# A change to a kernel

A Trainium2 kernel in raw Bass. Each change is traced through the code before it is run; then its result is given, and at the end why.

## The inputs

From the reference program:

~~~python
kernel_name = 'mk_gnn_resnorm_d2_gnn_r8_bf14f5'
~~~

The reference program's inputs, by name, type and shape:

~~~text
x: float32 [1250, 512]
src: int32 [21250]
dst: int32 [21250]
edge_attr_4: float32 [21250, 4]
L0_gnn_Ws_self: float32 [3, 512, 512]
L0_gnn_Ws_neigh: float32 [3, 512, 512]
L0_gnn_bs: float32 [3, 512]
L1_gnn_mesh_nfeat: float32 [40962, 512]
L1_gnn_emb_W0: float32 [4, 512]
L1_gnn_emb_b0: float32 [512]
L1_gnn_emb_W1: float32 [512, 512]
L1_gnn_emb_b1: float32 [512]
L1_gnn_emb_g: float32 [512]
L1_gnn_emb_b: float32 [512]
L1_gnn_edge_W0: float32 [1536, 512]
L1_gnn_edge_b0: float32 [512]
L1_gnn_edge_W1: float32 [512, 512]
L1_gnn_edge_b1: float32 [512]
L1_gnn_edge_g: float32 [512]
L1_gnn_edge_beta: float32 [512]
L1_gnn_node_W0: float32 [1024, 512]
L1_gnn_node_b0: float32 [512]
L1_gnn_node_W1: float32 [512, 512]
L1_gnn_node_b1: float32 [512]
L1_gnn_node_g: float32 [512]
L1_gnn_node_beta: float32 [512]
~~~

## The kernel

This version passes the check below. Parts that the changes do not touch are left out, as marked.

~~~python
from contextlib import ExitStack
import concourse.bass as bass
from concourse import mybir
F32 = mybir.dt.float32
F32R = mybir.dt.float32r
BF16 = mybir.dt.bfloat16
I32 = mybir.dt.int32
I16 = mybir.dt.int16
ALU = mybir.AluOpType
ACT = mybir.ActivationFunctionType
AX = mybir.AxisListType
ds = bass.ds
P = 128
N = 1250
E = 21250
D = 512
A4 = 4
KC = D // P
NB = 10
NPB = N // NB
EP, EC = 125, E // 125
# ... lines 22 to 24 left out
STK = 32
EPS = 1e-5
SCAT = 17
GROUP = 4
GROUPS = TILES // GROUP
assert TILES % GROUP == 0 and EC % (2 * SCAT) == 0 and NPB * NB == N and EP * EC == E
def product(pe, out, lhs, rhs, chunks):
    for i, k in enumerate(chunks):
        pe.matmul(out, lhs[0](k), rhs[0](k), start=(i == 0), stop=False, skip_group_check=True)
        pe.matmul(out, lhs[0](k), rhs[1](k), start=False, stop=False, skip_group_check=True)
        last = pe.matmul(out, lhs[1](k), rhs[0](k), start=False, stop=(i == len(chunks) - 1),
                         skip_group_check=True)
# ... lines 37 to 39 left out
        self.engine, self.sem, self.n = engine, sem, 0
# ... lines 41 to 44 left out
def rows(vector):
    return vector.rearrange("(a n) -> a n", a=1)
def columns(vector):
    return vector.rearrange("(k p) -> p k", p=P)
def chunked(matrix):
    return matrix.rearrange("(k p) n -> p k n", p=P)
def phase_a(nc, ctx, t, scratch, keep):
# ... lines 52 to 58 stand in the diff
    dst_f, bucket, where, part = (sb(n, [EP, EC]) for n in ("dst_f", "bucket", "where", "part"))
    zero = sb("zero", [EP, EC])
    mask, scan = sb("mask", [EP, NB, EC]), sb("scan", [EP, NB, EC])
    totals, offset = sb("totals", [EP, NB]), sb("offset", [EP, NB])
# ... lines 63 to 69 left out
    before, ones = sb("before", [P, P]), sb("ones", [P, P])
# ... lines 71 to 100 left out
        sem(n) for n in ("centred", "turned", "turned_out", "gains_ok", "bias_mm", "cols_ok"))
# ... lines 102 to 109 left out
    matrices = [("square1", w1t[0], w1t[0]), ("fold_edge", w1gt[0], w0a), ("square2", w1t[1], w1t[1]),
                ("fold_node1", w1gt[0], wnb), ("fold_node2", w1gt[1], wnb)]
    vectors = [("lin1", cols[0][:, 0], w1t[0]), ("fold_edge_b", cols[0][:, 1], w0a), ("lin2", cols[1][:, 0], w1t[1]),
# ... lines 113 to 118 stand in the diff
        sp.dma_start(dst_i[:], t["dst"].rearrange("(p j) -> p j", p=EP)).then_inc(edges_in, 16)
        sp.dma_start(src_i[:], t["src"].rearrange("(p j) -> p j", p=EP)).then_inc(edges_in, 16)
        sp.dma_start(attr_in[:], t["edge_attr_4"].rearrange("(p j) a -> p (j a)", p=EP)).then_inc(edges_in, 16)
        sp.wait_ge(dve_const, 3)
        sp.dma_start(scratch["records"].rearrange("(p t) f -> p (t f)", p=P), pads[:]).then_inc(pads_out, 16)
        sp.dma_start(w1[0][:], chunked(t["L1_gnn_emb_W1"])).then_inc(weights_in, 16)
        sp.dma_start(w1[1][:], chunked(t["L1_gnn_edge_W1"])).then_inc(weights_in, 16)
        sp.dma_start(w0a[:], chunked(t["L1_gnn_edge_W0"][0:D, :])).then_inc(weights_in, 16)
        sp.dma_start(w0b[:], chunked(t["L1_gnn_edge_W0"][D:2 * D, :])).then_inc(weights_in, 16)
        sp.dma_start(wnb[:], chunked(t["L1_gnn_node_W0"][D:2 * D, :])).then_inc(weights_in, 16)
        for i, names in enumerate((("emb_b1", "emb_g", "emb_b"), ("edge_b1", "edge_g", "edge_beta"))):
            for j, name in enumerate(names):
# ... lines 131 to 134 left out
        for j in range(NJ):
            name, i = matrices[j // KC][0], j % KC
            sp.wait_ge(job_out_ok, j + 1)
            sp.dma_start(scratch[name][i * P:(i + 1) * P, :], jobs_out[j % 2][:]).then_inc(job_out[j % 2], 16)
        for r in range(len(vectors)):
            sp.wait_ge(row_out_ok, r + 1)
            sp.dma_start(rows(scratch[vectors[r][0]]), rows_out[r % 2][:]).then_inc(job_out[r % 2], 16)
        with sp.Fori(0, NB // 2 - 1) as i:
# ... lines 143 to 145 left out
            for u in range(2):
                sp.wait_ge(mesh_ok, 2 * i + u + 1)
                sp.dma_start(scratch["mesh_table"][ds((2 * i + u) * NPB, NPB), :], mesh_out[u][:]).then_inc(mesh_stored[u], 16)
        for u in range(2):
            n = NB - 2 + u
            sp.wait_ge(mesh_ok, n + 1)
            sp.dma_start(scratch["mesh_table"][n * NPB:(n + 1) * NPB, :], mesh_out[u][:]).then_inc(mesh_stored[u], 16)
        for u in range(2):
            sp.wait_ge(scattered[u], 16 * EC // 2)
        sp.dma_start(recs[:], scratch["records"].rearrange("(p t) f -> p t f", p=P)).then_inc(recs_in, 16)
# ... lines 156 to 159 left out
    def _(pool):
# ... lines 161 to 167 left out
        pool.affine_select(out=k["ident"][:], in_=k["ident"][:], compare_op=ALU.not_equal, fill=1.0, base=0,
# ... lines 169 to 171 left out
        def stage(u, j, fixed):
# ... lines 173 to 181 left out
            for c in range(SCAT):
                pool.indirect_dma_start(scratch["records"], bass.IndirectOffsetOnAxis(ap=stage_row[u][:, c:c + 1], axis=0),
# ... lines 184 to 192 left out
    def _(dve):
        chain = Chain(dve, dve_chain)
        dve.memset(k["ident"][:], 0.0).then_inc(dve_const, 1)
# ... lines 196 to 225 left out
        chain.after(dve.tensor_scalar(counts[:], bank[1][:, 0:NB], float(P - 1), None, ALU.add))
# ... lines 227 to 230 left out
        chain.after(dve.tensor_tensor_scan(out=ends[:], data0=tiles_f[:], data1=k["zeros"][:, 0:NB],
                                           initial=0.0, op0=ALU.add, op1=ALU.add))
        chain.after(dve.tensor_tensor(starts[:], ends[:], tiles_f[:], ALU.subtract))
        chain.after(dve.tensor_scalar(offset[:], starts[0:EP, :], float(P), -1.0, ALU.mult, ALU.add))
        chain.after(dve.tensor_tensor(offset[:], offset[:], bank[0][0:EP, 0:NB], ALU.add))
        for c in range(NB):
            to = where if c == 0 else part
            chain.after(dve.scalar_tensor_tensor(out=to[:], in0=scan[:, c, :], scalar=offset[:, c:c + 1], in1=mask[:, c, :],
                                                 op0=ALU.add, op1=ALU.mult))
            if c:
                chain.after(dve.tensor_tensor(where[:], where[:], part[:], ALU.add))
# ... lines 242 to 244 left out
        chain.after(dve.scalar_tensor_tensor(out=row_i[:], in0=slot_lo[:], scalar=float(TILES), in1=slot_hi[:],
                                             op0=ALU.mult, op1=ALU.add))
# ... lines 247 to 254 left out
        chain.after(dve.tensor_tensor(tile_step[:], tile_bucket[:, 1:], tile_bucket[:, :TILES], ALU.subtract))
        chain.after(dve.scalar_tensor_tensor(out=tile_flag[:], in0=tile_bucket[:, :TILES], scalar=1.0, in1=tile_step[:],
                                             op0=ALU.add, op1=ALU.mult))
# ... lines 258 to 287 left out
        dve.tensor_scalar(k["floor"][:], bank[3][:, 0:2], 1.0 / D, EPS, ALU.mult, ALU.add).then_inc(dve_const, 1)
        def mesh_copy(n, u, fixed):
# ... lines 290 to 292 left out
            dve.tensor_copy(mesh_out[u][:], bank[6 + u][0:NPB, :]).then_inc(mesh_ok, 1)
# ... lines 294 to 312 left out
    def _(act):
# ... lines 314 to 326 left out
        for r in range(len(vectors)):
            act.wait_ge(job_mm, NJ + r + 1)
            act.wait_ge(job_out[r % 2], 16 * (NJ // 2) + 16 * (r // 2))
            act.activation(rows_out[r % 2][:], bank[r % 2][0:1, :], ACT.Copy).then_inc(row_out_ok, 1)
        def mesh_copy(n, u, fixed):
# ... lines 332 to 334 left out
            act.activation(mesh_t[u][:, :, 0:NPB],
                           bank[4 + u][:].rearrange("p (k n) -> p k n", k=KC)[:, :, 0:NPB], ACT.Copy).then_inc(mesh_t_ok, 1)
# ... lines 337 to 342 left out
        for c in range(NB):
# ... lines 344 to 350 left out
            act.activation(k["degree"][:, c:c + 1], bank[3][:, 0:1], ACT.Copy).then_inc(counts_copied, 1)
            if c < NB - 1:
# ... lines 353 to 355 left out
                act.activation(bank[3][:, 0:2], zeros16[:, 0:2], ACT.Copy).then_inc(wiped, 1)
    @block.tensor
    def _(pe):
# ... lines 359 to 362 left out
        pe.matmul(bank[1][:, 0:NB], ones[0:EP, :], totals[:], start=True, stop=True).then_inc(totals_mm, 1)
        pe.wait_ge(centred, 3)
        pe.matmul(bank[2][:, 0:2], ones[:], bsum[:], start=True, stop=True).then_inc(bias_mm, 1)
# ... lines 366 to 373 left out
        for i in range(2):
            for c in range(KC):
                last = pe.matmul(bank[3][:, i:i + 1], ones[:], cols[i][:, 3, c:c + 1], start=(c == 0), stop=(c == KC - 1),
                                 skip_group_check=True)
# ... lines 378 to 426 left out
        def count(n, u, fixed):
# ... lines 428 to 433 left out
            pe.matmul(bank[3][:, 0:2], hot_dst[u][:], ones16[:], start=False, stop=False,
                      skip_group_check=True).then_inc(count_mm, 1)
# ... lines 436 to 442 left out
def need(engine, sem, value):
    if not isinstance(value, int) or value > 0:
        engine.wait_ge(sem, value)
# ... lines 446 to 455 left out
def phase_b(nc, ctx, t, scratch, keep):
    def sb(name, shape, dt=F32):
        return ctx.enter_context(nc.sbuf_tensor("b_" + name, shape, dt))
    def sem(name):
        return ctx.enter_context(nc.semaphore("b_" + name))
    bank = [ctx.enter_context(nc.psum_tensor(f"b_bank{i}", [P, 512], F32)) for i in range(8)]
    turn_bank, self_bank, neigh_bank, sum_bank = bank[0:2], bank[2:4], bank[4:6], bank[6:8]
# ... lines 463 to 467 left out
    bias = [sb(f"bias{i}", [NPB, D]) for i in range(2)]
# ... lines 469 to 478 left out
    stats = [sb(f"stats{i}", [NPB, 6]) for i in range(2)]
    moments = [sb(f"moments{i}", [NPB, 2]) for i in range(2)]
    dev = [sb(f"dev{i}", [NPB, 2]) for i in range(2)]
    k = keep
    h_in, w_in, bias_in = sem("h_in"), sem("w_in"), sem("bias_in")
    w_split, split_step, bias_free, chain_sem = sem("w_split"), sem("split_step"), sem("bias_free"), sem("chain")
    degree_ok, hc_ok, turned, ht_hi_ok, ht_lo_ok, prod_mm = (
        sem(n) for n in ("degree_ok", "hc_ok", "turned", "ht_hi_ok", "ht_lo_ok", "prod_mm"))
    self_ok, u_hi_ok, u_lo_ok = sem("self_ok"), sem("u_hi_ok"), sem("u_lo_ok")
    a_hi_ok, a_lo_ok, sum_mm, mixed_ok, h_ok = (sem(n) for n in ("a_hi_ok", "a_lo_ok", "sum_mm", "mixed_ok", "h_ok"))
# ... lines 489 to 503 left out
    def _(sp):
        sp.dma_start(h[:], t["x"].rearrange("(b p) d -> p b d", p=NPB)).then_inc(h_in, 16)
        for q in range(PASSES):
            if q:
                sp.wait_ge(w_split, q)
            for i in range(2):
                sp.dma_start(w[i][:], chunked(weights[q][i])).then_inc(w_in, 16)
            if q < LAYERS:
                if q:
                    sp.wait_ge(self_ok, NB * q)
                sp.dma_start(bias[0][:], rows(t["L0_gnn_bs"][q]).broadcast_to([NPB, D])).then_inc(bias_in, 16)
        sp.wait_ge(self_ok, NB * LAYERS)
        sp.dma_start(bias[0][:], rows(t["L1_gnn_node_b0"]).broadcast_to([NPB, D])).then_inc(bias_in, 16)
        sp.dma_start(bias[1][:], rows(t["L1_gnn_edge_b0"]).broadcast_to([NPB, D])).then_inc(bias_in, 16)
        sp.dma_start(bias2[:], rows(scratch["edge_shift"]).broadcast_to([NPB, D])).then_inc(bias_in, 16)
        def residual(i):
# ... lines 520 to 523 left out
            for u in range(2):
                n = 2 * i + u
                sp.wait_ge(out_ok, n + 1)
                sp.dma_start(node_rows(scratch["x1"], n), out[u][:, 0, :]).then_inc(x1_stored[u], 16)
        pairs(sp, residual)
        def results(i):
            for u in range(2):
                n = 2 * i + u
                sp.wait_ge(u_lo_ok, NB * LAYERS + n + 1)
                sp.dma_start(node_rows(scratch["node_own"], n), out[u][:, 0, :]).then_inc(stored[u], 16)
                sp.dma_start(node_rows(scratch["dst_table"], n), out[u][:, 1, :]).then_inc(stored[u], 16)
# ... lines 535 to 539 left out
    def _(pool):
        for q in range(PASSES):
# ... lines 542 to 547 left out
            pool.tensor_tensor(w_lo[1][:], w[1][:], w_hi[1][:].bitcast(F32), ALU.subtract).then_inc(w_split, 1)
        def deviation(i):
            for u in range(2):
# ... lines 551 to 553 left out
                pool.tensor_tensor(dev[u][:, 1:2], dev[u][:, 0:1], k["half"][0:NPB, :], ALU.pow).then_inc(dev_ok, 1)
        pairs(pool, deviation)
    @block.vector
    def _(dve):
# ... lines 558 to 560 left out
        def low(g, u):
            dve.wait_ge(ht_hi_ok, g + 1)
            need(dve, prod_mm, g - 1)
            dve.tensor_tensor(ht_lo[u][:, :, 0:NPB], spread(turn_bank[u]), ht_hi[u][:, :, 0:NPB].bitcast(F32),
                              ALU.subtract).then_inc(ht_lo_ok, 1)
        for q in range(PASSES):
            def evacuate(i, q=q):
                for u in range(2):
# ... lines 569 to 573 left out
                    if q < LAYERS:
                        dve.tensor_tensor(tile_of(h, n), self_bank[u][0:NPB, :], bias[0][:], ALU.add).then_inc(self_ok, 1)
                        dve.wait_ge(u_hi_ok, g + 1)
                        dve.tensor_tensor(tile_of(u_lo, n), neigh_bank[u][0:NPB, :], tile_of(u_hi, n).bitcast(F32),
                                          ALU.subtract).then_inc(u_lo_ok, 1)
                    else:
# ... lines 580 to 583 left out
                        dve.tensor_tensor(out[u][:, 0, :], self_bank[u][0:NPB, :], bias[0][:], ALU.add)
                        dve.tensor_tensor(out[u][:, 1, :], neigh_bank[u][0:NPB, :], bias[1][:], ALU.add).then_inc(u_lo_ok, 1)
            dve.wait_ge(bias_in, 16 * (q + 1) if q < LAYERS else 16 * (q + 3))
            if q == LAYERS:
                chain.after(dve.tensor_tensor(bias[1][:], bias[1][:], bias2[:], ALU.add))
# ... lines 589 to 592 left out
            def mix(i, q=q):
                for u in range(2):
# ... lines 595 to 597 left out
                    need(dve, sum_mm, g - 1)
                    dve.tensor_tensor(a_lo[u][:], tile_of(k["adj"], n)[0:NPB, :], a_hi[u][:].bitcast(F32),
                                      ALU.subtract).then_inc(a_lo_ok, 1)
                for u in range(2):
# ... lines 602 to 604 left out
                    if q < LAYERS - 1:
                        need(dve, h_ok, g - 1)
# ... lines 607 to 615 left out
                for u in range(2):
                    dve.wait_ge(res_ok, 2 * i + u + 1)
                    dve.bn_stats(stats[u][:], mixed[u][:]).then_inc(stats_ok, 1)
                for u in range(2):
                    dve.wait_ge(stats_ok, 2 * i + u + 1)
                    dve.sem_inc(tick, 1)
                    dve.bn_aggr(moments[u][:], stats[u][:]).then_inc(moments_ok, 1)
                for u in range(2):
                    dve.wait_ge(moments_ok, 2 * i + u + 1)
                    dve.tensor_scalar(dev[u][:, 0:1], moments[u][:, 1:2], EPS, None, ALU.add).then_inc(var_ok, 1)
                for u in range(2):
# ... lines 627 to 630 left out
                    dve.tensor_scalar(tile_of(h, n), mixed[u][:], moments[u][:, 0:1], dev[u][:, 1:2],
                                      ALU.subtract, ALU.mult).then_inc(h_ok, 1)
                    dve.tensor_scalar(out[u][:, 0, :], mixed[u][:], moments[u][:, 0:1], dev[u][:, 1:2],
                                      ALU.subtract, ALU.mult).then_inc(out_ok, 1)
            pairs(dve, mix)
    @block.scalar
    def _(act):
        def copy_h(q, n, u):
            g = NB * q + n
            if q:
                act.wait_ge(h_ok, NB * (q - 1) + n + 1)
            need(act, turned, g - 1)
            act.activation(hc[u][:], tile_of(h, n), ACT.Copy).then_inc(hc_ok, 1)
        def high(g, u):
            act.wait_ge(turned, g + 1)
            need(act, prod_mm, g - 1)
            act.activation(ht_hi[u][:, :, 0:NPB], spread(turn_bank[u]), ACT.Copy).then_inc(ht_hi_ok, 1)
        act.wait_ge(h_in, 16)
        for q in range(PASSES):
            def evacuate(i, q=q):
                for u in range(2):
# ... lines 652 to 656 left out
                    if q < LAYERS:
                        act.wait_ge(prod_mm, g + 1)
                        act.activation(tile_of(u_hi, n), neigh_bank[u][0:NPB, :], ACT.Copy).then_inc(u_hi_ok, 1)
# ... lines 660 to 664 left out
            def rectify(i, q=q):
                for u in range(2):
                    n = 2 * i + u
                    g = NB * q + n
                    need(act, sum_mm, g - 1)
                    act.activation(a_hi[u][:], tile_of(k["adj"], n)[0:NPB, :], ACT.Copy).then_inc(a_hi_ok, 1)
                if q < LAYERS - 1:
                    for u in range(2):
                        n = 2 * i + u
                        act.wait_ge(mixed_ok, NB * q + n + 1)
                        act.activation(tile_of(h, n), mixed[u][:], ACT.Relu).then_inc(h_ok, 1)
            pairs(act, rectify)
    @block.tensor
    def _(pe):
        def turn(g, u):
            pe.wait_ge(hc_ok, g + 1)
            need(pe, ht_lo_ok, g - 1)
            for c in range(KC):
                last = pe.transpose(turn_bank[u][:, c * P:c * P + NPB], hc[u][:, c * P:(c + 1) * P], k["ident"][0:NPB, 0:NPB])
            last.then_inc(turned, 1)
        for q in range(PASSES):
            def multiply(i, q=q):
                for u in range(2):
# ... lines 688 to 692 left out
                    if q < LAYERS:
                        need(pe, self_ok, g - 1)
                    need(pe, u_lo_ok, g - 1)
# ... lines 696 to 705 left out
            def add_up(i, q=q):
                for u in range(2):
                    g = NB * q + 2 * i + u
                    pe.wait_ge(a_lo_ok, g + 1)
                    need(pe, mixed_ok, g - 1)
# ... lines 711 to 714 left out
def phase_c(nc, ctx, t, scratch, keep):
    def sb(name, shape, dt=F32):
        return ctx.enter_context(nc.sbuf_tensor("c_" + name, shape, dt))
    def sem(name):
        return ctx.enter_context(nc.semaphore("c_" + name))
    def psum(name, width=512):
        return ctx.enter_context(nc.psum_tensor("c_" + name, [P, 512], F32))
    feat_bank, var1_bank, edge_bank, turn_bank, var2_bank = (
        psum(n) for n in ("feat_bank", "var1_bank", "edge_bank", "turn_bank", "var2_bank"))
# ... lines 724 to 734 stand in the diff
    stack = sb("stack", [P, GROUP, STK])
    attr_t = sb("attr_t", [P, P], F32R)
    at_nodes = [sb(f"at_nodes{i}", [P, 2], I32) for i in range(4)]
    node_at = sb("node_at", [P, TILES, 2], I32)
    dst_in = sb("dst_in", [P, TILES])
    from_src = [sb(f"from_src{i}", [P, D]) for i in range(4)]
    from_dst = [sb(f"from_dst{i}", [P, D]) for i in range(4)]
    pt_f = [sb(f"pt_f{i}", [P, KC, P]) for i in range(2)]
# ... lines 743 to 750 stand in the diff
    var = [sb(f"var{i}", [P, 4]) for i in range(4)]
    dev = [sb(f"dev{i}", [P, 4]) for i in range(4)]
# ... lines 753 to 760 stand in the diff
    rh_hi = [sb(f"rh_hi{i}", [P, D], F32R) for i in range(2)]
# ... lines 762 to 772 stand in the diff
    var2_mm, var2_ok, bound2_ok, dev2_ok = (sem(n) for n in ("var2_mm", "var2_ok", "bound2_ok", "dev2_ok"))
    rp_hi_ok, rp_lo_ok, rh_hi_ok, rh_lo_ok, hot_ok = (sem(n) for n in ("rp_hi_ok", "rp_lo_ok", "rh_hi_ok", "rh_lo_ok", "hot_ok"))
    sums_mm, sums_read, sums_left = sem("sums_mm"), sem("sums_read"), sem("sums_left")
    def steps(engine, step):
        for u in range(GROUP):
            step(0, u)
        with engine.Fori(1, GROUPS - 1) as i:
            for u in range(GROUP):
                step(i, u)
        for u in range(GROUP):
# ... lines 783 to 785 left out
    def exists(n):
        return not isinstance(n, int) or 0 <= n < TILES
    block = ctx.enter_context(nc.Block())
    @block.sync
    def _(sp):
# ... lines 791 to 810 stand in the diff
            rec = k["recs"][:, g * GROUP:(g + 1) * GROUP, :] if isinstance(g, int) else k["recs"][:, ds(g * GROUP, GROUP), :]
            attr = rec[:, :, F_ATTR:F_ATTR + A4]
            if not isinstance(g, int) or g:
# ... lines 814 to 817 left out
            pool.sem_inc(tick, 1)
            pool.tensor_copy(stack[:, :, 0:A4], attr_hi[:].bitcast(F32))
            pool.tensor_copy(stack[:, :, 5:5 + A4], attr_hi[:].bitcast(F32))
# ... lines 821 to 827 stand in the diff
            pool.wait_ge(at_ok, n + 1)
            pool.sem_inc(tick, 1)
            pool.indirect_dma_start(from_src[u][:], None, scratch["mesh_table"],
                                    bass.IndirectOffsetOnAxis(ap=at_nodes[u][:, 0:1], axis=0)).then_inc(src_in[u], 16)
            pool.indirect_dma_start(from_dst[u][:], None, scratch["dst_table"],
                                    bass.IndirectOffsetOnAxis(ap=at_nodes[u][:, 1:2], axis=0)).then_inc(dst_rows_in[u], 16)
        def add(n, u):
# ... lines 835 to 837 left out
            pool.tensor_tensor(from_src[u][:], from_src[u][:], from_dst[u][:], ALU.add).then_inc(added_ok, 1)
        def step(i, u):
            n = GROUP * i + u
            if exists(n + 3):
                gather(n + 3, (u + 3) % 4)
            if u == 0 and exists(n + GROUP):
                build_stack(i + 1)
            pool.wait_ge(bound1_ok, n + 1)
            pool.tensor_tensor(dev[u][:, 0:1], var[u][:, 2:3], k["half"][:], ALU.pow).then_inc(dev1_ok, 1)
            if exists(n + 1):
                add(n + 1, (u + 1) % 4)
            if exists(n - 1):
                v = (u - 1) % 4
                pool.wait_ge(bound2_ok, n)
                pool.tensor_tensor(dev[v][:, 1:2], var[v][:, 3:4], k["half"][:], ALU.pow).then_inc(dev2_ok, 1)
# ... lines 853 to 859 left out
        pool.tensor_tensor(dev[3][:, 1:2], var[3][:, 3:4], k["half"][:], ALU.pow).then_inc(dev2_ok, 1)
    @block.vector
    def _(dve):
        dve.memset(stack[:], 0.0)
        dve.tensor_copy(node_at[:, :, 0], k["recs"][:, :, F_SRC])
        dve.tensor_copy(node_at[:, :, 1], k["recs"][:, :, F_DSTG])
        dve.tensor_copy(dst_in[:], k["recs"][:, :, F_DST])
        for u in range(4):
# ... lines 868 to 881 stand in the diff
        def low_p(n, u):
            dve.wait_ge(pt_f_ok, n + 1)
            need(dve, edge_mm, n - 1)
            dve.tensor_tensor(pt_lo[u % 2][:], pt_f[u % 2][:], pt_hi[u % 2][:].bitcast(F32), ALU.subtract).then_inc(pt_lo_ok, 1)
        def low_rh(n, u):
            dve.wait_ge(rh_hi_ok, n + 1)
            need(dve, sums_mm, n - 1)
            dve.scalar_tensor_tensor(out=rh_lo[u % 2][:], in0=h[u % 2][:], scalar=dev[u][:, 1:2], in1=rh_hi[u % 2][:].bitcast(F32),
                                     op0=ALU.mult, op1=ALU.subtract).then_inc(rh_lo_ok, 1)
# ... lines 891 to 904 left out
        def variance2(n, u):
            dve.wait_ge(var2_mm, n + 1)
            dve.tensor_tensor_reduce(var2_bank[:], var2_bank[:], h[u % 2][:], 1.0 / D, k["floor"][:, 1:2],
# ... lines 908 to 913 stand in the diff
            dve.tensor_tensor(ht_lo[u % 2][:], turn_bank[:].rearrange("p (k n) -> p k n", k=KC), ht_hi[u % 2][:].bitcast(F32),
                              ALU.subtract).then_inc(ht_lo_ok, 1)
        def step(i, u):
            n = GROUP * i + u
            if exists(n - 3):
# ... lines 919 to 921 left out
            dve.tensor_tensor_reduce(var1_bank[:], var1_bank[:], p[u % 2][:], 1.0 / D, k["floor"][:, 0:1],
                                     ALU.mult, ALU.add, var[u][:, 0:1]).then_inc(var1_ok, 1)
            dve.wait_ge(var1_ok, n + 1)
            dve.tensor_scalar(var[u][:, 2:3], var[u][:, 0:1], EPS, None, ALU.max).then_inc(bound1_ok, 1)
            if exists(n - 2):
                low_rh(n - 2, (u - 2) % 4)
            if exists(n + 1):
                low_p(n + 1, (u + 1) % 4)
            if exists(n - 1):
                low_ht(n - 1, (u - 1) % 4)
            dve.wait_ge(rp_hi_ok, n + 1)
            dve.scalar_tensor_tensor(out=rp_lo[u][:], in0=p[u % 2][:], scalar=dev[u][:, 0:1], in1=rp_hi[u][:].bitcast(F32),
# ... lines 934 to 943 stand in the diff
        low_ht(last, 3)
        leave(last - 2)
        low_rh(last - 1, 2)
        variance2(last, 3)
        leave(last - 1)
        low_rh(last, 3)
# ... lines 950 to 958 stand in the diff
        def turn_out(g):
            act.wait_ge(stack_turned, g + 1)
            act.activation(attr_t[:], turn_bank[:, 0:P], ACT.Copy).then_inc(attr_t_ok, 1)
        def hidden(n, u):
            act.wait_ge(pt_mm, n + 1)
            need(act, pt_lo_ok, n - 1)
            need(act, edge_mm, n - 1)
            act.activation(pt_hi[u % 2][:], feat_bank[:].rearrange("p (k n) -> p k n", k=KC), ACT.Silu).then_inc(pt_hi_ok, 1)
            act.activation(pt_f[u % 2][:], feat_bank[:].rearrange("p (k n) -> p k n", k=KC), ACT.Silu).then_inc(pt_f_ok, 1)
        def hidden_rows(n, u):
            act.wait_ge(p_mm, n + 1)
            need(act, rp_lo_ok, n - 1)
            act.activation(p[u % 2][:], feat_bank[:], ACT.Silu).then_inc(p_ok, 1)
        def high_rh(n, u):
            act.wait_ge(dev2_ok, n + 1)
            need(act, sums_mm, n - 1)
            act.activation(rh_hi[u % 2][:], h[u % 2][:], ACT.Copy, scale=dev[u][:, 1:2]).then_inc(rh_hi_ok, 1)
        def high_ht(n, u):
# ... lines 977 to 1005 stand in the diff
    @block.tensor
    def _(pe):
        def turn_stack(g):
            pe.wait_ge(stack_ok, g + 1)
            pe.transpose(turn_bank[:, 0:P], stack[:].rearrange("p t f -> p (t f)"), k["ident"][:]).then_inc(stack_turned, 1)
        def features(n, u):
            need(pe, p_ok, n)
            part = slice(STK * u, STK * (u + 1))
            for c in range(KC):
                last = pe.matmul(feat_bank[:, c * P:(c + 1) * P], w0[part, c * P:(c + 1) * P], attr_t[part, :],
                                 start=True, stop=True, skip_group_check=True)
            last.then_inc(pt_mm, 1)
        def feature_rows(n, u):
            pe.wait_ge(pt_f_ok, n + 1)
# ... lines 1020 to 1026 stand in the diff
                pe.matmul(to, left[0][:, c, :], m_lo[m][:, c, c * P:], start=False, stop=False, skip_group_check=True)
                last = pe.matmul(to, left[1][:, c, :], m_hi[m][:, c, c * P:], start=False, stop=(c == KC - 1),
# ... lines 1029 to 1042 stand in the diff
            pe.wait_ge(hot_ok, n + 1)
            pe.wait_ge(sums_left, pe.value_load(at(k["tile_bucket1"][0:1, :], n), min_val=1, max_val=NB))
            for bank, part in ((sum_p_bank, rp_hi[u]), (sum_p_bank, rp_lo[u]), (sum_h_bank, rh_hi[u % 2]), (sum_h_bank, rh_lo[u % 2])):
                pe.matmul(bank[:], hot[u][:], part[:], start=False, stop=False, skip_group_check=True)
            pe.matmul(sum_r_bank[:, 0:4], hot[u][:].bitcast(F32), dev[u][:], start=False, stop=False,
                      skip_group_check=True).then_inc(sums_mm, 1)
        def step(i, u):
            n = GROUP * i + u
            if u == GROUP - 1 and exists(n + 1):
                need(pe, ht_lo_ok, n - 1)
                turn_stack(i + 1)
                pe.wait_ge(attr_t_ok, i + 2)
# ... lines 1055 to 1068 stand in the diff
                pe.matmul(edge_bank[:], left[0], m_lo[1][:, c, :], start=False, stop=False, skip_group_check=True)
                last = pe.matmul(edge_bank[:], left[1], m_hi[1][:, c, :], start=False, stop=(c == KC - 1), skip_group_check=True)
            last.then_inc(edge_mm, 1)
            if exists(n - 1):
                variance2(n - 1, (u - 1) % 4)
            if exists(n - 2):
                sums(n - 2, (u - 2) % 4)
        pe.wait_ge(set_up, 1)
# ... lines 1077 to 1083 stand in the diff
        feature_rows(0, 0)
        pe.wait_ge(split_ok, 3)
        steps(pe, step)
        last = TILES - 1
# ... lines 1088 to 1091 left out
def phase_d(nc, ctx, t, scratch, keep, out_dram):
    def sb(name, shape, dt=F32):
        return ctx.enter_context(nc.sbuf_tensor("d_" + name, shape, dt))
    def sem(name):
        return ctx.enter_context(nc.semaphore("d_" + name))
    def psum(name):
        return ctx.enter_context(nc.psum_tensor("d_" + name, [P, 512], F32))
    turn_bank = [psum(f"turn_bank{i}") for i in range(2)]
    small_bank, hidden_bank, hturn_bank, node_bank = (psum(n) for n in ("small_bank", "hidden_bank", "hturn_bank", "node_bank"))
    mats = (scratch["fold_node1"], scratch["fold_node2"], t["L1_gnn_node_W1"])
# ... lines 1102 to 1109 left out
    s_lo = [sb(f"s_lo{j}", [P, KC, P], F32R) for j in range(2)]
    r_t = sb("r_t", [4, NPB])
    own = [sb(f"own{i}", [NPB, D]) for i in range(2)]
# ... lines 1113 to 1119 stand in the diff
    stored = [sem(f"stored{i}") for i in range(2)]
    copied, turned, r_turned, s_hi_ok, s_lo_ok, r_t_ok = (
        sem(n) for n in ("copied", "turned", "r_turned", "s_hi_ok", "s_lo_ok", "r_t_ok"))
    hidden_mm, own_ok, hidden_ok, hidden_turned, nt_hi_ok, nt_lo_ok, node_mm = (
        sem(n) for n in ("hidden_mm", "own_ok", "hidden_ok", "hidden_turned", "nt_hi_ok", "nt_lo_ok", "node_mm"))
# ... lines 1125 to 1128 left out
    block = ctx.enter_context(nc.Block())
    @block.sync
    def _(sp):
        for i, m in enumerate(mats):
            sp.dma_start(m_f[i][:], chunked(m)).then_inc(mat_in, 16)
        sp.wait_ge(zeroed, 1)
        for i, name in enumerate(("node_r1", "node_r2", "node_count")):
            sp.dma_start(row_fold[i:i + 1, :], rows(scratch[name])).then_inc(row_in, 16)
        for to, name in ((b1, "node_b1"), (gain, "node_g"), (shift, "node_beta")):
            sp.dma_start(to[:], rows(t["L1_gnn_" + name]).broadcast_to([NPB, D])).then_inc(row_in, 16)
        def tiles(i):
            for u in range(2):
                n = 2 * i + u
                need(sp, final_ok, n - 1)
                sp.dma_start(own[u][:], node_rows(scratch["node_own"], n)).then_inc(tile_in[u], 16)
                sp.dma_start(x1[u][:], node_rows(scratch["x1"], n)).then_inc(tile_in[u], 16)
# ... lines 1145 to 1152 left out
    def _(pool):
        pool.memset(row_fold[:], 0.0).then_inc(zeroed, 1)
        def tiles(i):
            for u in range(2):
                for norm in range(2):
                    m = 2 * (2 * i + u) + norm
                    pool.wait_ge(var_ok, m + 1)
                    pool.tensor_tensor(dev[:, 1:2], dev[:, 0:1], k["half"][0:NPB, :], ALU.pow).then_inc(dev_ok, 1)
        pairs(pool, tiles)
    @block.vector
    def _(dve):
        for i in range(3):
            dve.wait_ge(mat_hi_ok, i + 1)
            dve.tensor_tensor(m_lo[i][:], m_f[i][:], m_hi[i][:].bitcast(F32), ALU.subtract).then_inc(mat_ok, 1)
        def low_sums(n):
            need(dve, hidden_mm, n)
            dve.wait_ge(r_turned, n + 1)
            dve.tensor_copy(r_t[:], small_bank[0:4, 0:NPB]).then_inc(r_t_ok, 1)
            for j in range(2):
                dve.wait_ge(s_hi_ok, 2 * n + j + 1)
                dve.tensor_tensor(s_lo[j][:, :, 0:NPB], spread(turn_bank[j]), s_hi[j][:, :, 0:NPB].bitcast(F32),
                                  ALU.subtract).then_inc(s_lo_ok, 1)
        def tiles(i):
            for u in range(2):
# ... lines 1177 to 1183 left out
                dve.tensor_tensor(nt_lo[:, :, 0:NPB], spread(hturn_bank), nt_hi[:, :, 0:NPB].bitcast(F32),
                                  ALU.subtract).then_inc(nt_lo_ok, 1)
                at = [0]
                def done(ins):
                    at[0] += 1
                    ins.then_inc(y_step, 1)
# ... lines 1190 to 1198 stand in the diff
                done(dve.tensor_tensor(y[:], y[:], gain[:], ALU.mult))
# ... lines 1200 to 1208 stand in the diff
                    dve.wait_ge(stored[u], (n - u) * 8)
                dve.tensor_scalar(final[u][:], y[:], moments[:, 0:1], dev[:, 1:2], ALU.subtract, ALU.mult).then_inc(final_ok, 1)
                done(dve.memset(stats[:], 0.0))
# ... lines 1212 to 1216 left out
    def _(act):
        for i in range(3):
            act.wait_ge(mat_in, 48)
            act.activation(m_hi[i][:], m_f[i][:], ACT.Copy).then_inc(mat_hi_ok, 1)
        def copy_sums(n, u):
            need(act, turned, 2 * (n - 1))
            need(act, r_turned, n - 1)
            for j, s in enumerate((k["sum_p"], k["sum_h"])):
                act.activation(s_in[j][u][:], tile_of(s, n)[0:NPB, :], ACT.Copy)
            act.activation(r_in[u][:], tile_of(k["sum_r"], n)[0:NPB, :], ACT.Copy).then_inc(copied, 1)
        def high_sums(n):
            need(act, hidden_mm, n)
            for j in range(2):
                act.wait_ge(turned, 2 * n + j + 1)
                act.activation(s_hi[j][:, :, 0:NPB], spread(turn_bank[j]), ACT.Copy).then_inc(s_hi_ok, 1)
        def tiles(i):
            for u in range(2):
# ... lines 1234 to 1238 left out
                act.activation(hidden[:], own[u][:], ACT.Silu).then_inc(hidden_ok, 1)
# ... lines 1240 to 1242 left out
                need(act, node_mm, n)
                act.activation(nt_hi[:, :, 0:NPB], spread(hturn_bank), ACT.Copy).then_inc(nt_hi_ok, 1)
# ... lines 1245 to 1248 left out
    def _(pe):
        def turn_sums(n, u):
            pe.wait_ge(copied, n + 1)
            need(pe, s_lo_ok, 2 * n)
            need(pe, r_t_ok, n)
            for j in range(2):
                for c in range(KC):
                    last = pe.transpose(turn_bank[j][:, c * P:c * P + NPB], s_in[j][u][:, c * P:(c + 1) * P], k["ident"][0:NPB, 0:NPB])
                last.then_inc(turned, 1)
            pe.matmul(small_bank[0:4, 0:NPB], r_in[u][:], k["ident"][0:NPB, 0:NPB], start=True, stop=True).then_inc(r_turned, 1)
        def tiles(i):
            for u in range(2):
# ... lines 1261 to 1263 left out
                need(pe, own_ok, n)
                out = hidden_bank[0:NPB, :]
                pe.matmul(out, r_t[:], row_fold[:], start=True, stop=False, skip_group_check=True)
                for j in range(2):
                    for c in range(KC):
                        pe.matmul(out, s_hi[j][:, c, 0:NPB], m_hi[j][:, c, :], start=False, stop=False, skip_group_check=True)
                        pe.matmul(out, s_hi[j][:, c, 0:NPB], m_lo[j][:, c, :], start=False, stop=False, skip_group_check=True)
                        last = pe.matmul(out, s_lo[j][:, c, 0:NPB], m_hi[j][:, c, :], start=False,
                                         stop=(j == 1 and c == KC - 1), skip_group_check=True)
# ... lines 1273 to 1276 left out
                need(pe, nt_lo_ok, n)
                for c in range(KC):
                    last = pe.transpose(hturn_bank[:, c * P:c * P + NPB], hidden[:, c * P:(c + 1) * P], k["ident"][0:NPB, 0:NPB])
                last.then_inc(hidden_turned, 1)
                pe.wait_ge(nt_lo_ok, n + 1)
                need(pe, y_step, (n - 1) * STEPS + 1)
# ... lines 1283 to 1288 left out
SCRATCH = {"records": (P * TILES, REC), "mesh_table": (N, D), "dst_table": (N, D), "x1": (N, D), "node_own": (N, D),
# ... lines 1290 to 1292 left out
KEEP = {"ident": ([P, P], F32), "grid": ([P, P], F32), "half": ([P, 1], F32), "zeros": ([P, 16], F32),
# ... lines 1294 to 1298 left out
def build(nc, t, outs):
    with ExitStack() as whole:
        scratch = {n: nc.dram_tensor("s_" + n, list(s), F32, kind="Internal").ap() for n, s in SCRATCH.items()}
        keep = {n: whole.enter_context(nc.sbuf_tensor("k_" + n, s, d)) for n, (s, d) in KEEP.items()}
        with ExitStack() as both:
            keep.update({n: both.enter_context(nc.sbuf_tensor("k_" + n, s, d)) for n, (s, d) in KEEP_AB.items()})
            for phase in (phase_a, phase_b):
                with ExitStack() as ctx:
                    phase(nc, ctx, t, scratch, keep)
        keep.update({n: whole.enter_context(nc.sbuf_tensor("k_" + n, s, d)) for n, (s, d) in KEEP_CD.items()})
        with ExitStack() as ctx:
            phase_c(nc, ctx, t, scratch, keep)
        with ExitStack() as ctx:
            phase_d(nc, ctx, t, scratch, keep, outs[0])
_OUTS = [((N, D), "float32")]
def kernel(**inputs):
# ... lines 1315 to 1324 left out
    for i, (shape, dtype) in enumerate(_OUTS):
        dt = _mybir.dt.from_np(_np.dtype(dtype))
        outs.append(nc.dram_tensor(f"out_{i}_dram", shape, dt, kind="ExternalOutput").ap())
# ... lines 1328 to 1331 left out
~~~

## The check

Each version is built for the chip and then run in the instruction-level simulator with its race detector on. The run must end, and the outputs must be finite and agree with the reference within bounds. A version can fail by a data race, a semaphore race, a deadlock, NaN or inf, wrong values, a read of memory that it has not written, or a refusal by the build. The simulator fills memory that was never written with NaN and refuses most reads of bytes that still belong to an earlier tile. The race detector takes semaphore waits and drains, with what follows from them, as order. Queue order serves between TensorE's matmuls and transposes, except in the row-tile case below; on another engine it does not order a compute instruction's write after an earlier compute instruction's read, whatever the distance. It also counts as data races, when nothing orders them, two engines on one PSUM bank and 32-partition quadrant, reads included; two matmuls from different row tiles of one tiling mode into one bank and quadrant; and two Pool instructions in which different Q7 cores both read or both write the same 16 partitions, the cores being counted from each operand's start partition. A wait on an engine's compute instruction covers its earlier compute instructions. Most reads of SBUF or PSUM bytes last written under another tensor's name are refused, padding included.

## Change 1, to the kernel above

~~~diff
--- before.py
+++ after.py
@@ -52,7 +52,9 @@
     def sb(name, shape, dt=F32):
         return ctx.enter_context(nc.sbuf_tensor("a_" + name, shape, dt))
     def sem(name):
-        return ctx.enter_context(nc.semaphore("a_" + name))
+        semaphores.append(nc.alloc_semaphore("a_" + name))
+        return semaphores[-1]
+    semaphores = []
     bank = [ctx.enter_context(nc.psum_tensor(f"a_bank{i}", [P, 512], F32)) for i in range(8)]
     src_i, dst_i = sb("src_i", [EP, EC], I32), sb("dst_i", [EP, EC], I32)
     attr_in = sb("attr_in", [EP, EC * A4])
@@ -113,6 +115,8 @@
                ("edge_shift", cols[0][:, 2], w0a), ("node_r1", cols[0][:, 1], wnb),
                ("node_r2", cols[1][:, 1], wnb), ("node_count", shift_sum, wnb)]
     NJ = len(matrices) * KC
+    ctx.callback(nc.all_engine_barrier)
+    ctx.callback(lambda: nc.clear_and_free_semaphores(semaphores))
     block = ctx.enter_context(nc.Block())
     @block.sync
     def _(sp):
@@ -724,11 +728,10 @@
     sum_p_bank, sum_h_bank, sum_r_bank = psum("sum_p_bank"), psum("sum_h_bank"), psum("sum_r_bank")
     mats = ("square1", "fold_edge", "square2")
     biases = ("lin1", "fold_edge_b", "lin2")
-    staging = sb("staging", [P, KC, D])
     m_hi = [sb(f"m_hi{i}", [P, KC, D], F32R) for i in range(3)]
     m_lo = [sb(f"m_lo{i}", [P, KC, D], F32R) for i in range(3)]
-    bias = sb("bias", [2, 3, D], F32R)
-    ones2 = sb("ones2", [2, P], F32R)
+    bias = sb("bias", [P, 3, D])
+    ident = sb("ident", [P, P], F32R)
     w0 = sb("w0", [P, D], F32R)
     zeros16 = sb("zeros16", [P, 512], BF16)
     attr_hi = sb("attr_hi", [P, GROUP, A4], F32R)
@@ -743,8 +746,9 @@
     pt_hi = [sb(f"pt_hi{i}", [P, KC, P], F32R) for i in range(2)]
     pt_lo = [sb(f"pt_lo{i}", [P, KC, P], F32R) for i in range(2)]
     p = [sb(f"p{i}", [P, D]) for i in range(2)]
-    z = [sb(f"z{i}", [P, D]) for i in range(2)]
     h = [sb(f"h{i}", [P, D]) for i in range(2)]
+    h_hi = [sb(f"h_hi{i}", [P, D], F32R) for i in range(2)]
+    h_lo = [sb(f"h_lo{i}", [P, D], F32R) for i in range(2)]
     ht_hi = [sb(f"ht_hi{i}", [P, KC, P], F32R) for i in range(2)]
     ht_lo = [sb(f"ht_lo{i}", [P, KC, P], F32R) for i in range(2)]
     hot = [sb(f"hot{i}", [P, P], F32R) for i in range(4)]
@@ -753,8 +757,7 @@
     with ExitStack() as early:
         def sb_early(name, shape, dt=F32):
             return early.enter_context(nc.sbuf_tensor("c_" + name, shape, dt))
-        bias_f = sb_early("bias_f", [1, 3, D])
-        bias_hi, bias_lo = sb_early("bias_hi", [1, 3, D], F32R), sb_early("bias_lo", [1, 3, D], F32R)
+        staging = sb_early("staging", [P, KC, D])
         w0_f, w0_hi, w0_lo = sb_early("w0_f", [A4 + 1, D]), sb_early("w0_hi", [A4 + 1, D], F32R), sb_early("w0_lo", [A4 + 1, D], F32R)
     rp_hi = [sb(f"rp_hi{i}", [P, D], F32R) for i in range(4)]
     rp_lo = [sb(f"rp_lo{i}", [P, D], F32R) for i in range(4)]
@@ -762,11 +765,14 @@
     rh_lo = [sb(f"rh_lo{i}", [P, D], F32R) for i in range(2)]
     k = keep
     mat_in, small_in, split_ok, mat_hi_ok = sem("mat_in"), sem("small_in"), sem("split_ok"), sem("mat_hi_ok")
+    ident_ok = sem("ident_ok")
     rows_split, placed, set_up, tick, w0_zero = sem("rows_split"), sem("placed"), sem("set_up"), sem("tick"), sem("w0_zero")
     attr_hi_ok, stack_ok, stack_turned, attr_t_ok = (sem(n) for n in ("attr_hi_ok", "stack_ok", "stack_turned", "attr_t_ok"))
     pt_mm, p_mm, pt_hi_ok, pt_f_ok, p_ok, pt_lo_ok = (sem(n) for n in ("pt_mm", "p_mm", "pt_hi_ok", "pt_f_ok", "p_ok", "pt_lo_ok"))
     var1_mm, var1_ok, bound1_ok, dev1_ok = (sem(n) for n in ("var1_mm", "var1_ok", "bound1_ok", "dev1_ok"))
     at_ok, added_ok, edge_mm, z_ok, h_ok = (sem(n) for n in ("at_ok", "added_ok", "edge_mm", "z_ok", "h_ok"))
+    h_lo_ok, bias_in = sem("h_lo_ok"), sem("bias_in")
+    var1_set, edge_set, var2_set = sem("var1_set"), sem("edge_set"), sem("var2_set")
     src_in = [sem(f"src_in{i}") for i in range(4)]
     dst_rows_in = [sem(f"dst_in{i}") for i in range(4)]
     h_turned, ht_hi_ok, ht_lo_ok = sem("h_turned"), sem("ht_hi_ok"), sem("ht_lo_ok")
@@ -791,20 +797,18 @@
         sp.dma_start(w0_f[0:A4, :], t["L1_gnn_emb_W0"]).then_inc(small_in, 16)
         sp.dma_start(w0_f[A4:A4 + 1, :], rows(t["L1_gnn_emb_b0"])).then_inc(small_in, 16)
         for i, name in enumerate(biases):
-            sp.dma_start(bias_f[:, i, :], rows(scratch[name])).then_inc(small_in, 16)
-        sp.wait_ge(rows_split, 4)
+            sp.dma_start(bias[:, i, :], rows(scratch[name]).broadcast_to([P, D])).then_inc(bias_in, 16)
+        sp.dma_start(staging[:], chunked(scratch[mats[0]])).then_inc(mat_in, 16)
+        sp.wait_ge(rows_split, 2)
         sp.wait_ge(w0_zero, 1)
         for j in range(GROUP):
             base = STK * j
             sp.dma_start(w0[base:base + 5, :].bitcast(F32), w0_hi[:].bitcast(F32)).then_inc(placed, 16)
             sp.dma_start(w0[base + 5:base + 10, :].bitcast(F32), w0_lo[:].bitcast(F32)).then_inc(placed, 16)
             sp.dma_start(w0[base + 10:base + 14, :].bitcast(F32), w0_hi[0:A4, :].bitcast(F32)).then_inc(placed, 16)
-        sp.dma_start(bias[0:1, :, :].bitcast(F32), bias_hi[:].bitcast(F32)).then_inc(placed, 16)
-        sp.dma_start(bias[1:2, :, :].bitcast(F32), bias_lo[:].bitcast(F32)).then_inc(placed, 16)
-        for i, name in enumerate(mats):
-            if i:
-                sp.wait_ge(split_ok, i)
-            sp.dma_start(staging[:], chunked(scratch[name])).then_inc(mat_in, 16)
+        for i in (1, 2):
+            sp.wait_ge(split_ok, i)
+            sp.dma_start(staging[:], chunked(scratch[mats[i]])).then_inc(mat_in, 16)
     @block.gpsimd
     def _(pool):
         def build_stack(g):
@@ -821,7 +825,7 @@
             pool.tensor_tensor(stack[:, :, 10:10 + A4], attr, attr_hi[:].bitcast(F32), ALU.subtract).then_inc(stack_ok, 1)
         def gather(n, u):
             if not isinstance(n, int) or n >= 4:
-                pool.wait_ge(z_ok, n - 3)
+                pool.wait_ge(h_ok, n - 3)
                 pool.sem_inc(tick, 1)
             pool.tensor_copy(at_nodes[u][:], node_at[:, n, :] if isinstance(n, int)
                              else node_at[:, ds(n, 1), :].rearrange("p a b -> p (a b)")).then_inc(at_ok, 1)
@@ -868,14 +872,12 @@
             dve.memset(dev[u][:, 2:3], 1.0)
             dve.memset(dev[u][:, 3:4], 0.0)
         dve.memset(zeros16[:], 0.0)
-        dve.memset(ones2[:].bitcast(F32), 1.0)
         dve.memset(w0[:].bitcast(F32), 0.0).then_inc(w0_zero, 1)
         dve.wait_ge(w0_zero, 1)
         dve.memset(stack[:, :, A4:A4 + 1], 1.0)
         dve.memset(stack[:, :, 2 * A4 + 1:2 * A4 + 2], 1.0).then_inc(set_up, 1)
-        dve.wait_ge(rows_split, 2)
+        dve.wait_ge(rows_split, 1)
         dve.tensor_tensor(w0_lo[:], w0_f[:], w0_hi[:].bitcast(F32), ALU.subtract).then_inc(rows_split, 1)
-        dve.tensor_tensor(bias_lo[:], bias_f[:], bias_hi[:].bitcast(F32), ALU.subtract).then_inc(rows_split, 1)
         for i in range(3):
             dve.wait_ge(mat_hi_ok, i + 1)
             dve.tensor_tensor(m_lo[i][:], staging[:], m_hi[i][:].bitcast(F32), ALU.subtract).then_inc(split_ok, 1)
@@ -908,6 +910,10 @@
                                      ALU.mult, ALU.add, var[u][:, 1:2]).then_inc(var2_ok, 1)
             dve.wait_ge(var2_ok, n + 1)
             dve.tensor_scalar(var[u][:, 3:4], var[u][:, 1:2], EPS, None, ALU.max).then_inc(bound2_ok, 1)
+        def low_h(n, u):
+            dve.wait_ge(h_ok, n + 1)
+            need(dve, h_turned, n - 1)
+            dve.tensor_tensor(h_lo[u % 2][:], h[u % 2][:], h_hi[u % 2][:].bitcast(F32), ALU.subtract).then_inc(h_lo_ok, 1)
         def low_ht(n, u):
             dve.wait_ge(ht_hi_ok, n + 1)
             need(dve, var2_mm, n - 1)
@@ -934,10 +940,11 @@
                                      op0=ALU.mult, op1=ALU.subtract).then_inc(rp_lo_ok, 1)
             dve.wait_ge(edge_mm, n + 1)
             dve.wait_ge(added_ok, n + 1)
-            dve.scalar_tensor_tensor(out=z[u % 2][:], in0=edge_bank[:], scalar=dev[u][:, 0:1], in1=from_src[u][:],
+            dve.scalar_tensor_tensor(out=from_src[u][:], in0=edge_bank[:], scalar=dev[u][:, 0:1], in1=from_src[u][:],
                                      op0=ALU.mult, op1=ALU.add).then_inc(z_ok, 1)
             if exists(n - 1):
                 variance2(n - 1, (u - 1) % 4)
+            low_h(n, u)
         low_p(0, 0)
         steps(dve, step)
         last = TILES - 1
@@ -950,9 +957,9 @@
         leave(last)
     @block.scalar
     def _(act):
-        act.wait_ge(small_in, 80)
+        act.wait_ge(small_in, 32)
         act.activation(w0_hi[:], w0_f[:], ACT.Copy).then_inc(rows_split, 1)
-        act.activation(bias_hi[:], bias_f[:], ACT.Copy).then_inc(rows_split, 1)
+        act.activation(ident[:], k["ident"][:], ACT.Copy).then_inc(ident_ok, 1)
         for i in range(3):
             act.wait_ge(mat_in, 16 * (i + 1))
             act.activation(m_hi[i][:], staging[:], ACT.Copy).then_inc(mat_hi_ok, 1)
@@ -977,29 +984,46 @@
             act.wait_ge(h_turned, n + 1)
             need(act, var2_mm, n - 1)
             act.activation(ht_hi[u % 2][:], turn_bank[:].rearrange("p (k n) -> p k n", k=KC), ACT.Copy).then_inc(ht_hi_ok, 1)
+        def bias_into(bank, m, bank_set):
+            act.activation(bank[:], bias[:, m, :], ACT.Copy).then_inc(bank_set, 1)
         def step(i, u):
             n = GROUP * i + u
             if u == GROUP - 1 and exists(n + 1):
                 turn_out(i + 1)
             if exists(n + 1):
                 hidden(n + 1, (u + 1) % 4)
+            if exists(n - 1):
+                need(act, var2_ok, n - 1)
+                bias_into(var2_bank, 2, var2_set)
             if exists(n - 2):
                 high_rh(n - 2, (u - 2) % 4)
             if exists(n + 1):
                 hidden_rows(n + 1, (u + 1) % 4)
             if exists(n - 1):
                 high_ht(n - 1, (u - 1) % 4)
+            if exists(n + 1):
+                act.wait_ge(var1_ok, n + 1)
+                bias_into(var1_bank, 0, var1_set)
             act.wait_ge(dev1_ok, n + 1)
             need(act, sums_mm, n - 3)
             act.activation(rp_hi[u][:], p[u % 2][:], ACT.Copy, scale=dev[u][:, 0:1]).then_inc(rp_hi_ok, 1)
             act.wait_ge(z_ok, n + 1)
             need(act, rh_lo_ok, n - 1)
-            act.activation(h[u % 2][:], z[u % 2][:], ACT.Silu).then_inc(h_ok, 1)
+            need(act, h_turned, n - 1)
+            act.activation(h_hi[u % 2][:], from_src[u][:], ACT.Silu)
+            act.activation(h[u % 2][:], from_src[u][:], ACT.Silu).then_inc(h_ok, 1)
+            if exists(n + 1):
+                bias_into(edge_bank, 1, edge_set)
+        act.wait_ge(bias_in, 48)
+        bias_into(var1_bank, 0, var1_set)
+        bias_into(edge_bank, 1, edge_set)
         turn_out(0)
         hidden(0, 0)
         hidden_rows(0, 0)
         steps(act, step)
         last = TILES - 1
+        act.wait_ge(var2_ok, last)
+        bias_into(var2_bank, 2, var2_set)
         high_ht(last, 3)
         high_rh(last - 1, 2)
         high_rh(last, 3)
@@ -1020,7 +1044,6 @@
             part = slice(STK * u, STK * (u + 1))
             pe.matmul(feat_bank[:], attr_t[part, :], w0[part, :], start=True, stop=True).then_inc(p_mm, 1)
         def square(out, left, m):
-            pe.matmul(out[:], ones2[:], bias[:, m, :], start=True, stop=False, skip_group_check=True)
             for c in range(KC):
                 to = out[:, c * P:]
                 pe.matmul(to, left[0][:, c, :], m_hi[m][:, c, c * P:], start=False, stop=False, skip_group_check=True)
@@ -1029,14 +1052,16 @@
                                  skip_group_check=True)
             return last
         def turn_h(n, u):
-            pe.wait_ge(h_ok, n + 1)
+            pe.wait_ge(h_lo_ok, n + 1)
             need(pe, ht_lo_ok, n)
             for c in range(KC):
-                last = pe.transpose(turn_bank[:, c * P:(c + 1) * P], h[u % 2][:, c * P:(c + 1) * P], k["ident"][:])
+                for part in (h_hi, h_lo):
+                    last = pe.matmul(turn_bank[:, c * P:(c + 1) * P], part[u % 2][:, c * P:(c + 1) * P], ident[:],
+                                     start=(part is h_hi), stop=(part is h_lo), skip_group_check=True)
             last.then_inc(h_turned, 1)
         def variance2(n, u):
             pe.wait_ge(ht_lo_ok, n + 1)
-            need(pe, var2_ok, n)
+            pe.wait_ge(var2_set, n + 1)
             square(var2_bank, (ht_hi[u % 2], ht_lo[u % 2]), 2).then_inc(var2_mm, 1)
         def sums(n, u):
             pe.wait_ge(rp_lo_ok, n + 1)
@@ -1055,14 +1080,13 @@
             if exists(n + 1):
                 features(n + 1, (u + 1) % 4)
             pe.wait_ge(pt_lo_ok, n + 1)
-            need(pe, var1_ok, n)
+            pe.wait_ge(var1_set, n + 1)
             square(var1_bank, (pt_hi[u % 2], pt_lo[u % 2]), 0).then_inc(var1_mm, 1)
             if exists(n + 1):
                 feature_rows(n + 1, (u + 1) % 4)
             if exists(n - 1):
                 turn_h(n - 1, (u - 1) % 4)
-            need(pe, z_ok, n)
-            pe.matmul(edge_bank[:], ones2[:], bias[:, 1, :], start=True, stop=False, skip_group_check=True)
+            pe.wait_ge(edge_set, n + 1)
             for c in range(KC):
                 left = (pt_hi[u % 2][:, c, :], pt_lo[u % 2][:, c, :])
                 pe.matmul(edge_bank[:], left[0], m_hi[1][:, c, :], start=False, stop=False, skip_group_check=True)
@@ -1077,7 +1101,8 @@
         for bank in (sum_p_bank, sum_h_bank, sum_r_bank):
             pe.matmul(bank[:], zeros16[:, 0:P], zeros16[:], start=True, stop=False, skip_group_check=True)
         pe.sem_inc(sums_left, 1)
-        pe.wait_ge(placed, 16 * (3 * GROUP + 2))
+        pe.wait_ge(placed, 16 * 3 * GROUP)
+        pe.wait_ge(ident_ok, 1)
         turn_stack(0)
         pe.wait_ge(attr_t_ok, 1)
         features(0, 0)
@@ -1113,7 +1138,7 @@
     x1 = [sb(f"x1{i}", [NPB, D]) for i in range(2)]
     hidden, y, final = sb("hidden", [NPB, D]), sb("y", [NPB, D]), [sb(f"final{i}", [NPB, D]) for i in range(2)]
     nt_hi, nt_lo = sb("nt_hi", [P, KC, P], F32R), sb("nt_lo", [P, KC, P], F32R)
-    stats, moments, dev = sb("stats", [NPB, 6]), sb("moments", [NPB, 2]), sb("dev", [NPB, 2])
+    stats, moments, dev = (sb(n, [NPB, 8]) for n in ("stats", "moments", "dev"))
     k = keep
     mat_in, row_in, mat_ok, mat_hi_ok, tick, zeroed = (sem(n) for n in ("mat_in", "row_in", "mat_ok", "mat_hi_ok", "tick", "zeroed"))
     tile_in = [sem(f"tile_in{i}") for i in range(2)]
@@ -1190,9 +1215,9 @@
                     dve.wait_ge(y_step, n * STEPS + at[0])
                 dve.wait_ge(node_mm, n + 1)
                 done(dve.tensor_tensor(y[:], node_bank[0:NPB, :], b1[:], ALU.add))
-                done(dve.bn_stats(stats[:], y[:]))
+                done(dve.bn_stats(stats[:, 0:6], y[:]))
                 dve.sem_inc(tick, 1)
-                done(dve.bn_aggr(moments[:], stats[:]))
+                done(dve.bn_aggr(moments[:, 0:2], stats[:, 0:6]))
                 dve.tensor_scalar(dev[:, 0:1], moments[:, 1:2], EPS, None, ALU.add).then_inc(var_ok, 1)
                 dve.wait_ge(dev_ok, 2 * n + 1)
                 done(dve.tensor_scalar(y[:], y[:], moments[:, 0:1], dev[:, 1:2], ALU.subtract, ALU.mult))
@@ -1200,9 +1225,9 @@
                 done(dve.tensor_tensor(y[:], y[:], shift[:], ALU.add))
                 done(dve.tensor_tensor(y[:], y[:], x1[u][:], ALU.add))
                 done(dve.tensor_tensor(y[:], y[:], x1[u][:], ALU.add))
-                done(dve.bn_stats(stats[:], y[:]))
+                done(dve.bn_stats(stats[:, 0:6], y[:]))
                 dve.sem_inc(tick, 1)
-                done(dve.bn_aggr(moments[:], stats[:]))
+                done(dve.bn_aggr(moments[:, 0:2], stats[:, 0:6]))
                 dve.tensor_scalar(dev[:, 0:1], moments[:, 1:2], EPS, None, ALU.add).then_inc(var_ok, 1)
                 dve.wait_ge(dev_ok, 2 * n + 2)
                 if not (isinstance(n, int) and n < 2):
~~~

### Trace

1. The diff, hunk by hunk.
 - Phase A: semaphores come from `alloc_semaphore`; two exit callbacks are added, a clear-and-free and an all-engine barrier.
 - Phase C buffers: `staging` moves into the `early` region; `bias` becomes `[P, 3, D]` fp32; `ones2`, `z`, `bias_f`, `bias_hi` and `bias_lo` go; `ident`, `h_hi` and `h_lo` come.
 - New semaphores: `ident_ok`, `h_lo_ok`, `bias_in`, `var1_set`, `edge_set`, `var2_set`.
 - SP: bias broadcasts, the first matrix load earlier, and new counts for `rows_split` and `placed`.
 - Pool: `gather` waits on `h_ok` instead of `z_ok`.
 - DVE: z is written in place into `from_src[u]`; `low_h` is added.
 - ACT: `bias_into` writes three PSUM banks; a second Silu goes into `h_hi`.
 - PE: the `start=True` bias matmuls are removed from `square` and the edge product; `turn_h` becomes pairs of matmuls.
 - Phase D: `stats`, `moments` and `dev` widen to 8 columns, with slices.

2. Phase A exit. Exit order is last in, first out: the block closes, then the clear runs, then the barrier. Can a late DMA increment meet the clear? SP waits for `scattered[u]`; its remaining final waits would be in lines 156 to 159, which are left out. The printed lines show no increment left open.

3. Setup counts. ACT waits `small_in` 32, and two DMAs give 32. `rows_split` gets one from ACT (`w0_hi`) and one from DVE (`w0_lo`, after waiting for 1), so SP's wait for 2 is met. `placed` gets 3 * 4 DMAs of 16, which is 192, equal to `16 * 3 * GROUP`. `bias_in` gets 48, awaited before the first `bias_into`. The staging reloads wait `split_ok` 1 and 2; each such DVE subtraction follows ACT's read through `mat_hi_ok`. All close.

4. The `early` overlay. `staging` takes 8192 bytes and the three w0 buffers 6144, together 14336. Over them lie `rp_hi` (8192) and part of `rp_lo`. Can `rp_hi[0]` be written while staging is still read? ACT writes it after `dev1_ok`, which follows `var1_mm`; PE does not enter `steps` before `split_ok` 3. The w0 copies are read by the `placed` DMAs, which PE awaits first. Both close. The early region used to hold 24576 bytes, equal to the rp/rh set over it. Persistent space loses staging 8192 and z 4096 and gains 8192 for `h_hi` and `h_lo`, so it shrinks.

5. The hand-offs of h, at n = 5. ACT waits `z_ok` 6, `rh_lo_ok` 4 and `h_turned` 4, then writes `h_hi[1]` and `h[1]`. The old readers are `high_rh(3)`, `low_rh(3)`, DVE `variance2(3)`, `low_h(3)` and `turn_h(3)`. `rh_lo_ok` 4 covers `low_rh(3)` and, through its wait on `rh_hi_ok`, `high_rh(3)`; the earlier DVE instructions `variance2(3)` and `low_h(3)` are covered too. `h_turned` 4 covers `turn_h(3)`. The unsignalled `h_hi` Silu is covered by `h_ok` on the next one. `low_h` waits `h_turned` 4 before overwriting `h_lo[1]`. Pool's gather(8) overwrites `from_src[0]` after `h_ok` 5, so both Silu reads of tile 4 are done. Closed.

6. Does the new wait ring deadlock? Take step 5.
 - PE needs `pt_lo_ok` 6 and `var1_set` 6. The latter comes from ACT's initial write plus steps 0 to 4. PE's `turn_h(4)` needs `h_lo_ok` 5, from the end of DVE step 4. The edge product needs `edge_set` 6, from the end of ACT step 4.
 - ACT's var2 bias needs `var2_ok` 4, from DVE step 4, and gives `var2_set` 5, which PE's `variance2(4)` wants. ACT's `var1_ok` 6 needs only PE's square and DVE up to its reduce.
 - Step 0 uses the two initial sets. At the last tile no further var1 or edge set is made or wanted; the tail sets var2 once after `var2_ok` equals last.
 No cycle appears.

7. Bank sharing. `bias_into(var1_bank)` follows `var1_ok`, the edge write follows `z_ok` n + 1, and the var2 write follows `var2_ok`; PE waits for each set. ACT, PE and DVE are ordered on each bank. An fp32 ScalarE write to PSUM is legal.

8. `turn_h`. For each chunk the hi matmul has `start=True` and the lo matmul follows immediately. The next chunk's start clears the bank's bits, but the earlier chunk is already complete and the data stay. `ident` is awaited through `ident_ok`. The sum is hi + lo, transposed. Closed.

9. The seeds. Does a matmul with `start=False` add to the bias that ACT wrote? The Trainium skill (PSUM) says that ScalarE writes neither set nor clear `has_written`, that a matmul without `first_mm` overwrites where the bit is clear, and that only a zero seed is safe either way. After the change no matmul in phase C has `start=True` on `var1_bank`, `edge_bank` or `var2_bank`; the zero matmuls cover only `sum_p_bank`, `sum_h_bank` and `sum_r_bank`. The bits are therefore those that phase B left.

10. Bits by bank. If the banks are given out in declaration order, phase C has feat 0, var1 1, edge 2, turn 3, var2 4. Phase B has turn 0 and 1, self 2 and 3, neigh 4 and 5, sum 6 and 7.
 - Edge lies on `self_bank[0]` and var2 on `neigh_bank[0]`. `product` begins with a `start=True` matmul; the full 512 columns that the drains read are set over 125 rows. By quadrant, that sets all 128. These seeds are added to.
 - `var1_bank` lies on `turn_bank[1]`. Its last user is four fp32 transposes into columns `c * P` to `c * P + 124`. The bank is rewritten for every second tile without accumulating, so each transpose acts as a start and clears the whole bank. After c = 3 only columns 384 to 508 are set; 0 to 383 and 509 to 511 are clear.

11. First trip on `var1_bank`, n = 0. ACT writes lin1 over 512 columns. The c = 0 matmul writes all 512 with `start=False`: 387 columns overwrite the seed and 125 add to it. All bits are then set, and the following matmuls accumulate. DVE multiplies by `p[0]` and reduces to `var[0]`, short of most of the lin1 term. At n = 1 the bits are set, so the seed counts, as on a middle tile and the last.

12. Who feels it? `var[0][:, 0:1]` gives `dev[0][:, 0:1]`, which scales `rp_hi[0]`, `rp_lo[0]` and z for the 128 slots of tile 0, then the sums of the first nodes. The term is linear in `emb_b1`. It would vanish if that bias were zero; the input draw is not printed, so the size of the error is open. No NaN follows: DVE bounds the variance below with EPS.

13. Phase D. `bn_stats` writes `stats[:, 0:6]` and `bn_aggr` writes `moments[:, 0:2]`; the reads stay in `stats[:, 0:6]`, `moments[:, 0:2]` and `dev[:, 0:2]`. No unwritten column is read. Closed.

14. Weighing. Waits, counts, overlay and space close. One fault is left and is met on every schedule: the non-zero seed in `var1_bank` is partly overwritten on tile 0, because the start matmul has gone and the bits left by phase B's transposes are clear. It gives finite wrong variances on 128 slots. Whether they exceed the bound depends on the bias magnitude and the tolerance; the hi/lo splitting throughout suggests that close agreement is wanted. The forecast is wrong values, with a real chance that the error stays within bounds.

Verdict before the run: it gives wrong values (chance of passing: 42 in 100).

### Result

The version passed the check.

## Why change 1 passed

A near version failed with a semaphore race:

~~~text
SemaphoreRace: SP (I-1449) increments semaphore 100:b_h_in from 0 to 16 but is not ordered after Pool (I-1445), which cleared it: on hardware the increment may land before that and be discarded.
~~~

From that version to this one:

~~~diff
--- before.py
+++ after.py
@@ -116,4 +116,5 @@
                ("node_r2", cols[1][:, 1], wnb), ("node_count", shift_sum, wnb)]
     NJ = len(matrices) * KC
+    ctx.callback(nc.all_engine_barrier)
     ctx.callback(lambda: nc.clear_and_free_semaphores(semaphores))
     block = ctx.enter_context(nc.Block())
~~~

The riskiest place is the hand-over from phase A to phase B. `clear_and_free_semaphores(semaphores)` clears phase A's semaphores and frees them for reuse. Phase B's first semaphore is `h_in`, and its first SP instruction, `sp.dma_start(h[:], ...)`, increments it by 16 with no wait before it.

The near version lacks `ctx.callback(nc.all_engine_barrier)`. Its message names the pair: SP (I-1449) takes `b_h_in` from 0 to 16, unordered after Pool (I-1445), which cleared it.

Exit callbacks run last in, first out. The barrier is registered before the clear, so it runs after it and holds SP until Pool has cleared. The rule, that an increment must be ordered after the clear of its semaphore, comes from the message; the order of the two calls comes from the code.

In phase C, ACT seeds `var1_bank`, `edge_bank` and `var2_bank`, and no `start=True` matmul touches them any longer. The simulator's outputs stayed within bounds. Whether every seed was added or a small part was lost is not shown. The Trainium skill's PSUM page calls only a zero seed safe either way, because ScalarE leaves the bits alone. The pass does not settle this for a chip (not run).

The trace in hindsight. Step 10 was unproved as a basis for a verdict. It says each fp32 transpose "acts as a start and clears the whole bank". The flag of `pe.transpose` is not printed, and the PSUM page states clearing whatever the flag for transposes of 1- or 2-byte elements. Step 10 also made the bank map conditional ("If the banks are given out in declaration order"), yet step 14 called the loss "met on every schedule".

Step 12 had already left the size of `emb_b1`'s term open and confined the effect to tile 0's 128 slots. That supported a risk, not a forecast of values out of bounds. Step 14 also called the seed in `var1_bank` non-zero, which step 12 had left open. Which of these assumptions failed is not shown; the passing version still has the ScalarE seeds.

Step 2 gave the right exit order but asked only about late increments into the clear. It never looked forward to `.then_inc(h_in, 16)`, SP's first instruction of phase B, which is what the barrier orders.

To carry over. When semaphores are cleared and freed between phases, find the next phase's first increment on each engine and check that a barrier runs after the clear, reading exit callbacks in reverse. When ScalarE seeds replace `start=True` matmuls, keep an unproved bit state and an unknown bias size as a risk, not a certainty.
